# Gating of the hidden-state DMA transposes on the sync queue: waits gathered ahead of a small carrier DMA, with the high and low transposes issued back to back

A Trainium2 kernel in raw Bass, reviewed for correctness before it was run.

## The reference

~~~python
import numpy as np
import jax
import jax.numpy as jnp
def _softmax(x, axis=-1):
    return jax.nn.softmax(x, axis=axis)
def _gelu(x):
    return jax.nn.gelu(x, approximate=True)
def _silu(x):
    return jax.nn.silu(x)
def _sigmoid(x):
    return jax.nn.sigmoid(x)
def _layernorm(x, axis=-1, eps=1e-05):
    m = jnp.mean(x, axis=axis, keepdims=True)
    v = jnp.var(x, axis=axis, keepdims=True)
    return (x - m) / jnp.sqrt(v + eps)
def _scatter_add(tgt, idx, src, axis=0):
    return tgt.at[idx].add(src)
def _segment_sum(src, seg, n):
    return jax.ops.segment_sum(src, seg, n)
kernel_name = 'mk_adj_preln_d2_adj_r2_bc7299'
def setup_inputs(seed: int=0):
    np.random.seed(seed)
    _w = jnp.asarray
    def _rec_inputs():
        import jax
        import jax.numpy as jnp
        _gk = jax.random.key(seed)
        x = -0.001547 + 1.001 * jax.random.normal(jax.random.fold_in(_gk, 1), (128, 128, 256), jnp.float32)
        _w = (1.0 + jnp.arange(128, dtype=jnp.float32)) ** (-0.5)
        _w = _w / _w.mean()
        _pij = jnp.clip(0.0625 * _w[:, None] * _w[None, :], 0.0, 1.0)
        _a = jax.random.uniform(jax.random.fold_in(_gk, 2), (128, 128)) < _pij
        _a = jnp.logical_or(_a, jnp.swapaxes(_a, -1, -2))
        _a = jnp.logical_or(_a, jnp.eye(128, dtype=bool))
        _af = _a.astype(jnp.float32)
        _af = _af * jax.random.uniform(jax.random.fold_in(_gk, 3), (128, 128), jnp.float32, 0.05, 0.237401)
        adj = _af
        return (x, adj)
    x, adj = _rec_inputs()
    def _L0_gnn_setup():
        import jax, jax.numpy as jnp
        import numpy as np
        key = jax.random.key(seed)
        k1, k2, k3, k4 = jax.random.split(key, 4)
        B, D, N = (4, 128, 256)
        scale = 1.0 / np.sqrt(2 * D)
        x = jax.random.normal(k1, (B, D, N), dtype=jnp.float32)
        W1 = jax.random.normal(k2, (D, D), dtype=jnp.float32) * scale
        W2 = jax.random.normal(k3, (D, D), dtype=jnp.float32) * scale
        b = jax.random.normal(k4, (D,), dtype=jnp.float32) * scale
        return {'x': x, 'W1': W1, 'W2': W2, 'b': b}
    _L0_gnn_all = _L0_gnn_setup()
    _L0_gnn_in = {k: v for k, v in _L0_gnn_all.items() if k in ('b',)}
    del _L0_gnn_all
    def _L1_gnn_setup():
        import jax, jax.numpy as jnp
        import numpy as np
        B, N, D, H = (16, 1025, 256, 8)
        LN_EPS = 1e-05
        def _make_mask(key, n):
            n_proto = n - 1
            adj = jax.random.bernoulli(key, 0.03, (n_proto, n_proto)).astype(jnp.float32)
            adj = jnp.clip(adj + adj.T + jnp.eye(n_proto, dtype=jnp.float32), 0.0, 1.0)
            mask = jnp.zeros((n, n), dtype=jnp.float32)
            mask = mask.at[0, :].set(1.0).at[:, 0].set(1.0)
            mask = mask.at[1:, 1:].set(adj)
            return mask
        key = jax.random.key(seed)
        ks = jax.random.split(key, 7)
        s = 1.0 / np.sqrt(D)
        return {'x': jax.random.normal(ks[0], (B, N, D), dtype=jnp.float32), 'w_qkv': jax.random.uniform(ks[1], (D, 3 * D), dtype=jnp.float32, minval=-s, maxval=s), 'w_proj': jax.random.uniform(ks[2], (D, D), dtype=jnp.float32, minval=-s, maxval=s), 'b_proj': jnp.zeros((D,), dtype=jnp.float32), 'ln_gamma': jnp.ones((D,), dtype=jnp.float32), 'ln_beta': jnp.zeros((D,), dtype=jnp.float32), 'attn_mask': _make_mask(ks[3], N)}
    _L1_gnn_all = _L1_gnn_setup()
    _L1_gnn_in = {k: v for k, v in _L1_gnn_all.items() if k in ('w_qkv', 'w_proj', 'b_proj', 'ln_gamma', 'ln_beta')}
    del _L1_gnn_all
    return {'x': x, 'adj': adj, 'L0_gnn_b': _L0_gnn_in['b'], 'L1_gnn_w_qkv': _L1_gnn_in['w_qkv'], 'L1_gnn_w_proj': _L1_gnn_in['w_proj'], 'L1_gnn_b_proj': _L1_gnn_in['b_proj'], 'L1_gnn_ln_gamma': _L1_gnn_in['ln_gamma'], 'L1_gnn_ln_beta': _L1_gnn_in['ln_beta']}
def reference(x, adj, L0_gnn_b, L1_gnn_w_qkv, L1_gnn_w_proj, L1_gnn_b_proj, L1_gnn_ln_gamma, L1_gnn_ln_beta):
    import jax
    import jax.numpy as jnp
    def _L0_gnn_ref(x, W1, W2, b):
        import jax, jax.numpy as jnp
        import numpy as np
        A = jnp.einsum('od,bdn->bon', W1, x)
        C = jnp.einsum('od,bdn->bon', W2, x) + b[None, :, None]
        pre = A[:, :, None, :] + (C - A)[:, :, :, None]
        out = jnp.max(jax.nn.relu(pre), axis=-1)
        return out
    def _L1_gnn_ref(x, w_qkv, w_proj, b_proj, ln_gamma, ln_beta, attn_mask):
        import jax, jax.numpy as jnp
        import numpy as np
        B, N, D, H = (16, 1025, 256, 8)
        LN_EPS = 1e-05
        def _make_mask(key, n):
            n_proto = n - 1
            adj = jax.random.bernoulli(key, 0.03, (n_proto, n_proto)).astype(jnp.float32)
            adj = jnp.clip(adj + adj.T + jnp.eye(n_proto, dtype=jnp.float32), 0.0, 1.0)
            mask = jnp.zeros((n, n), dtype=jnp.float32)
            mask = mask.at[0, :].set(1.0).at[:, 0].set(1.0)
            mask = mask.at[1:, 1:].set(adj)
            return mask
        b, n, d = x.shape
        hd = d // H
        scale = hd ** (-0.5)
        qkv = (x @ w_qkv).reshape(b, n, 3, H, hd).transpose(2, 0, 3, 1, 4)
        q, k, v = (qkv[0], qkv[1], qkv[2])
        attn = jnp.einsum('bhnd,bhmd->bhnm', q, k) * scale
        attn = jnp.where(attn_mask[None, None] == 0, -jnp.inf, attn)
        attn = jax.nn.softmax(attn, axis=-1)
        o = jnp.einsum('bhnm,bhmd->bhnd', attn, v).transpose(0, 2, 1, 3).reshape(b, n, d)
        o = o @ w_proj + b_proj
        mu = jnp.mean(o, axis=-1, keepdims=True)
        var = jnp.mean(jnp.square(o - mu), axis=-1, keepdims=True)
        ln = (o - mu) * jax.lax.rsqrt(var + LN_EPS) * ln_gamma + ln_beta
        return o + ln
    h = jnp.maximum(_layernorm(x, axis=-1), 0.0)
    x = x + _L0_gnn_ref(h, adj, adj, L0_gnn_b)
    h = jnp.maximum(_layernorm(x, axis=-1), 0.0)
    x = x + _L1_gnn_ref(h, L1_gnn_w_qkv, L1_gnn_w_proj, L1_gnn_b_proj, L1_gnn_ln_gamma, L1_gnn_ln_beta, adj)
    return x
_drawn_inputs = setup_inputs
def setup_inputs(seed=0):
    import zlib
    import numpy as np
    out = dict(_drawn_inputs(seed))
    spreads = {'L1_gnn_b_proj': (0.0, 0.1), 'L1_gnn_ln_gamma': (1.0, 0.2), 'L1_gnn_ln_beta': (0.0, 0.1)}
    factors = {}
    for name, (base, spread) in spreads.items():
        noise = np.random.default_rng([zlib.crc32(name.encode()), seed]).standard_normal(out[name].shape)
        drawn = base * np.exp(spread * noise) if base else spread * noise
        out[name] = jnp.asarray(drawn.astype(out[name].dtype))
    for name, factor in factors.items():
        out[name] = (out[name] * factor).astype(out[name].dtype)
    return out
~~~

## The kernel before

This version passed the check below.

~~~python
from contextlib import ExitStack
import numpy as np
import concourse.bass as bass
from concourse import mybir
B, N, D = 128, 128, 256
H, HD = 8, 32
G = 4
STEPS = B // G
P = 128
DC = D // P
HC = P // HD
UNITS = G * DC
STACK = 3 * HD
ROWS = STACK + 2
WS = 16.0
MS = 32.0
MASKED = -1e30
SCALE = float(HD) ** -0.5 / (WS * WS)
EPS = 1e-5
SC_SLOTS = 3
SUM_SEL = 2.0 ** -8
ROW_SEL = 2.0 ** -8
OS = WS * ROW_SEL / SUM_SEL
P_SLOTS = 4
PAIRS = 4 * DC * G * N
DMAS = 3 * HC
ACT_CONST = 4
DVE_CONST = 14 + 2 * HC
def build(nc, x, adj, bias0, w_qkv, w_proj, b_proj, gamma, beta, out):
    F32, F16, BF16 = mybir.dt.float32, mybir.dt.float16, mybir.dt.bfloat16
    ALU, ACT, AX = mybir.AluOpType, mybir.ActivationFunctionType, mybir.AxisListType
    with ExitStack() as ctx:
        def sb(name, shape, dt=F32):
            return ctx.enter_context(nc.sbuf_tensor(name, shape, dt))
        def ps(name, shape, dt=F32):
            return ctx.enter_context(nc.psum_tensor(name, shape, dt))
        def sem(name):
            return ctx.enter_context(nc.semaphore(name))
        adj_sb = sb("adj_sb", [P, N])
        w_sb = sb("w_sb", [P, DC, 3 * D])
        wp_sb = sb("wp_sb", [P, DC, D])
        gamma_sb = sb("gamma_sb", [P, D])
        beta_sb = sb("beta_sb", [P, D])
        bproj_sb = sb("bproj_sb", [P, D])
        bproj_r1 = sb("bproj_r1", [P, D])
        bproj_r2 = sb("bproj_r2", [P, D])
        bias0_sb = sb("bias0_sb", [P, 1])
        w_hi = sb("w_hi", [P, DC, 3 * D], F16)
        w_lo = sb("w_lo", [P, DC, 3 * D], F16)
        adjT_hi = sb("adjT_hi", [P, N], F16)
        adjT_lo = sb("adjT_lo", [P, N], F16)
        mask_q = sb("mask_q", [P, HC, N], BF16)
        mask_k = sb("mask_k", [P, HC, N], BF16)
        bp_parts = sb("bp_parts", [P, 3, D], F16)
        bp_rows = sb("bp_rows", [P, D], F16)
        bias_ones = sb("bias_ones", [P, P], F16)
        identf = sb("identf", [P, P])
        ident16 = sb("ident16", [P, P], F16)
        identb = sb("identb", [P, P], BF16)
        sel_sum = sb("sel_sum", [P, UNITS, HD])
        sel_row = sb("sel_row", [P, UNITS, HC, HD], F16)
        lo_pick = sb("lo_pick", [P, HC, UNITS])
        lo_rows = sb("lo_rows", [P, 1])
        wp_hi = sb("wp_hi", [P, DC, D], F16)
        wp_lo = sb("wp_lo", [P, DC, D], F16)
        mhalf = sb("mhalf", [P, G])
        dve_cell = sb("dve_cell", [P, 2])
        pool_cell = sb("pool_cell", [P, 4])
        x_sb = sb("x_sb", [P, 2, G, D])
        y_sb = sb("y_sb", [P, 2, G, D])
        st1 = sb("st1", [P, G, 6])
        mv1 = sb("mv1", [P, G, 2])
        negm1 = sb("negm1", [P, G])
        ve1 = sb("ve1", [P, G])
        rstd1 = sb("rstd1", [P, G])
        z_sb = sb("z_sb", [P, G, D])
        h_hi = sb("h_hi", [P, G, D], F16)
        h_lo = sb("h_lo", [P, G, D], F16)
        hT = sb("hT", [P, 2, 2, G, DC, N], F16)
        amax = sb("amax", [P, G])
        l0 = sb("l0", [P, 2, G])
        v_sb = sb("v_sb", [P, 2, G, D])
        pairs = sb("pairs", [P, 2, DC, 2, G * N], F16)
        stack = sb("stack", [P, 2, 2, H, G, N], F16)
        smax = sb("smax", [P, H, G])
        crow = sb("crow", [H * G, 2, N], F16)
        p_sb = sb("p_sb", [P, P_SLOTS, HC, N])
        pv_sb = sb("pv_sb", [P, G, DC, N])
        rsum = sb("rsum", [P, N])
        rsum16 = sb("rsum16", [P, N], F16)
        rpair = sb("rpair", [P, N], F16)
        oT = sb("oT", [P, G, DC, N])
        oT_hi = sb("oT_hi", [P, G, DC, N], F16)
        oT_lo = sb("oT_lo", [P, G, DC, N], F16)
        o_sb = sb("o_sb", [P, G, D])
        st2 = sb("st2", [P, G, 6])
        mv2 = sb("mv2", [P, G, 2])
        ve2 = sb("ve2", [P, G])
        rstd2 = sb("rstd2", [P, G])
        t_sb = sb("t_sb", [P, G, D])
        sc_ps = [ps(f"sc_ps{i}", [P, HC, N]) for i in range(SC_SLOTS)]
        a_ps = [ps(f"a_ps{i}", [P, G * N]) for i in range(2)]
        sum_ps = ps("sum_ps", [P, 4, N])
        pv_ps = ps("pv_ps", [P, 2 * DC, N])
        o_ps = ps("o_ps", [P, 2, D])
        core_load = sem("core_load")
        c_load = sem("c_load")
        pool_const = sem("pool_const")
        act_const = sem("act_const")
        dve_const = sem("dve_const")
        adjT_ps = sem("adjT_ps")
        x_loaded = sem("x_loaded")
        stats1 = sem("stats1")
        mv1_ready = sem("mv1_ready")
        norm1 = sem("norm1")
        z_ready = sem("z_ready")
        hhi_ready = sem("hhi_ready")
        hlo_ready = sem("hlo_ready")
        hT_in = sem("hT_in")
        a_psum = sem("a_psum")
        amax_ready = sem("amax_ready")
        l0_ready = sem("l0_ready")
        v_psum = sem("v_psum")
        v_ready = sem("v_ready")
        qk_psum = sem("qk_psum")
        qkhi_ready = sem("qkhi_ready")
        qklo_ready = sem("qklo_ready")
        stacked = [sem(f"stacked{j}") for j in range(DC)]
        s_psum = sem("s_psum")
        smax_ready = sem("smax_ready")
        maxT_psum = sem("maxT_psum")
        chi_ready = sem("chi_ready")
        clo_ready = sem("clo_ready")
        crow_in = sem("crow_in")
        st_psum = sem("st_psum")
        p_ready = sem("p_ready")
        pv_psum = sem("pv_psum")
        pv_ready = sem("pv_ready")
        rsum_ready = sem("rsum_ready")
        rsum16_ready = sem("rsum16_ready")
        rpair_ready = sem("rpair_ready")
        r_psum = sem("r_psum")
        oT_ready = sem("oT_ready")
        ohi_ready = sem("ohi_ready")
        olo_ready = sem("olo_ready")
        o_psum = sem("o_psum")
        o_ready = sem("o_ready")
        stats2 = sem("stats2")
        mv2_ready = sem("mv2_ready")
        norm2 = sem("norm2")
        y_init = sem("y_init")
        y_beta = sem("y_beta")
        y_o = sem("y_o")
        tg_ready = sem("tg_ready")
        y_ready = sem("y_ready")
        stored = sem("stored")
        pool_zero = sem("pool_zero")
        ms_rows = sem("ms_rows")
        xg = x.rearrange("(g b) n d -> g n b d", b=G)
        og = out.rearrange("(g b) n d -> g n b d", b=G)
        def wait(eng, s, value):
            if not isinstance(value, int) or value > 0:
                eng.wait_ge(s, value)
        def pipeline(eng, step):
            step(0, 0, True, False, False, True)
            step(1, 1, True, True, False, True)
            with eng.Fori(2, STEPS - 2, 2) as t:
                step(t, 0, True, True, True, True)
                step(t + 1, 1, True, True, True, True)
            step(STEPS - 2, 0, True, True, True, True)
            step(STEPS - 1, 1, True, True, True, False)
            step(STEPS, 0, False, True, True, False)
            step(STEPS + 1, 1, False, False, True, False)
        block = ctx.enter_context(nc.Block())
        @block.sync
        def _(sp):
            nc.sync.dma_start(x_sb[:, 0], xg[0]).then_inc(x_loaded, 16)
            nc.sync.dma_start(adj_sb[:], adj).then_inc(core_load, 16)
            nc.sync.dma_start(w_sb[:], w_qkv.rearrange("(c p) n -> p c n", p=P)).then_inc(core_load, 16)
            nc.sync.dma_start(wp_sb[:], w_proj.rearrange("(c p) n -> p c n", p=P)).then_inc(c_load, 16)
            nc.sync.dma_start(bias0_sb[:], bias0.rearrange("(p o) -> p o", o=1)).then_inc(c_load, 16)
            for vec, dst in ((gamma, gamma_sb), (beta, beta_sb), (b_proj, bproj_sb)):
                nc.sync.dma_start(dst[:], vec.rearrange("(o d) -> o d", o=1).to_broadcast([P, D])).then_inc(c_load, 16)
            def transpose_h(t, par):
                sp.wait_ge(hhi_ready, G * (t + 1))
                wait(sp, v_psum, 2 * (t - 1))
                nc.sync.dma_start_transpose(hT[:, par, 0].rearrange("p b c n -> p (b c) n"),
                                            h_hi[:].rearrange("p b d -> p (b d)")).then_inc(hT_in, 16)
                sp.wait_ge(hlo_ready, G * (t + 1))
                nc.sync.dma_start_transpose(hT[:, par, 1].rearrange("p b c n -> p (b c) n"),
                                            h_lo[:].rearrange("p b d -> p (b d)")).then_inc(hT_in, 16)
            def step(t, par, a, bc, d, prep):
                if bc:
                    for part, done in enumerate((chi_ready, clo_ready)):
                        sp.wait_ge(done, t)
                        row = stack[STACK + part:STACK + part + 1, 1 - par, 0].rearrange("p h b n -> p (h b) n")
                        nc.sync.dma_start(row, crow[:, part]).then_inc(crow_in, 16)
                if a:
                    for j in range(DC):
                        if j == 0:
                            wait(sp, st_psum, UNITS * (t - 1))
                        both = sp.snap(4 * t + 2 * j + 2) if not isinstance(t, int) else 4 * t + 2 * j + 2
                        wait(sp, qkhi_ready, both)
                        wait(sp, qklo_ready, both)
                        for i in range(HC):
                            head = slice(HD * i, HD * (i + 1))
                            high = bass.AP(pairs[:].tensor, HD * i * PAIRS + 2 * j * G * N,
                                           [[PAIRS, HD], [(2 * DC + 1) * G * N, 2], [1, G * N]])
                            for blk, src in enumerate((high, pairs[head, 0, j], pairs[head, 1, j])):
                                dst = stack[blk * HD:(blk + 1) * HD, par, :, HC * j + i]
                                nc.sync.dma_start(dst.rearrange("p s b n -> p s (b n)"), src).then_inc(stacked[j], 16)
                if prep:
                    transpose_h(t + 1, 1 - par)
            transpose_h(0, 0)
            pipeline(sp, step)
        @block.tensor
        def _(pe):
            pe.wait_ge(core_load, 16 * 2)
            pe.wait_ge(pool_const, 1)
            nc.tensor.transpose(sc_ps[0][:, 0, :], adj_sb[:], identf[:]).then_inc(adjT_ps, 1)
            pe.wait_ge(pool_const, 3)
            pe.wait_ge(act_const, 2)
            pe.wait_ge(dve_const, 3)
            def layer0(t, i):
                pe.wait_ge(qkhi_ready, 4 * t + i + 1)
                pe.wait_ge(qklo_ready, 4 * t + i + 1)
                for k, (w, h) in enumerate(((adjT_hi, h_hi), (adjT_hi, h_lo), (adjT_lo, h_hi))):
                    mm = nc.tensor.matmul(a_ps[i][:], w[:], h[:, 2 * i:2 * i + 2].rearrange("p b d -> p (b d)"),
                                          start=(k == 0), stop=(k == 2))
                mm.then_inc(a_psum, 1)
            def project_qk(t, par, c):
                if c == 0:
                    pe.wait_ge(hT_in, 32 * (t + 1))
                if c < 2:
                    wait(pe, v_ready, 2 * t - 1 + c)
                else:
                    pe.wait_ge(amax_ready, 2 * t + c - 1)
                col = (c % 2) * D + (c // 2) * P
                k = 0
                for w, part in ((w_hi, 0), (w_hi, 1), (w_lo, 0)):
                    for dc in range(DC):
                        mm = nc.tensor.matmul(a_ps[c % 2][:].rearrange("p (b n) -> p b n", b=G), w[:, dc, col:col + P],
                                              hT[:, par, part, :, dc],
                                              start=(k == 0), stop=(k == 5))
                        k += 1
                mm.then_inc(qk_psum, 1)
            def project_v(t, par, i):
                pe.wait_ge(qkhi_ready, 4 * t + 3 + i)
                pe.wait_ge(qklo_ready, 4 * t + 3 + i)
                for bb in range(2):
                    k = 0
                    for part, w in ((0, w_hi), (1, w_hi), (0, w_lo)):
                        for dc in range(DC):
                            mm = nc.tensor.matmul(a_ps[i][:, bb * D:(bb + 1) * D], hT[:, par, part, 2 * i + bb, dc],
                                                  w[:, dc, 2 * D:3 * D], start=(k == 0), stop=(k == 5))
                            k += 1
                mm.then_inc(v_psum, 1)
            def scores(g, par, u):
                j, b = u // G, u % G
                if b == 0:
                    pe.wait_ge(stacked[j], 16 * DMAS * (g + 1))
                if u < SC_SLOTS:
                    wait(pe, p_ready, UNITS * (g - 1) + (8, 6, 7)[u])
                else:
                    pe.wait_ge(smax_ready, UNITS * g + u - SC_SLOTS + 1)
                to = sc_ps[u % SC_SLOTS]
                nc.tensor.matmul(to[:].rearrange("p h n -> p (h n)"), identb[:],
                                 mask_q[:].rearrange("p h n -> p (h n)"), start=True, stop=False, skip_group_check=True)
                for i in range(HC):
                    h = HC * j + i
                    mm = nc.tensor.matmul(to[:, i], stack[0:STACK, par, 0, h, b], stack[0:STACK, par, 1, h, b],
                                          start=False, stop=True, skip_group_check=True)
                mm.then_inc(s_psum, 1)
            def transpose_max(g):
                pe.wait_ge(smax_ready, UNITS * (g + 1))
                wait(pe, rsum_ready, g)
                nc.tensor.transpose(sum_ps[0:H * G, 1, :], smax[:].rearrange("p h b -> p (h b)"),
                                    identf[:]).then_inc(maxT_psum, 1)
            def scores_T(g, par, u):
                b, j = u // DC, u % DC
                if u == 0:
                    pe.wait_ge(crow_in, 32 * (g + 1))
                if u < SC_SLOTS:
                    pe.wait_ge(smax_ready, UNITS * g + 6 + u)
                else:
                    pe.wait_ge(p_ready, UNITS * g + u - SC_SLOTS + 1)
                to = sc_ps[(UNITS + u) % SC_SLOTS]
                nc.tensor.matmul(to[:].rearrange("p h n -> p (h n)"), identb[:],
                                 mask_k[:].rearrange("p h n -> p (h n)"), start=True, stop=False, skip_group_check=True)
                for i in range(HC):
                    h = HC * j + i
                    mm = nc.tensor.matmul(to[:, i], stack[0:ROWS, par, 1, h, b], stack[0:ROWS, par, 0, h, b],
                                          start=False, stop=True, skip_group_check=True)
                mm.then_inc(st_psum, 1)
            def values(g, par, u):
                b, j = u // DC, u % DC
                pe.wait_ge(p_ready, UNITS * g + u + 1)
                if j == 0:
                    if b % 2 == 0:
                        pe.wait_ge(v_ready, 2 * g + b // 2 + 1)
                    wait(pe, pv_ready, G * g + b)
                if u == 0:
                    wait(pe, oT_ready, G * g)
                    wait(pe, rsum_ready, g)
                    pe.wait_ge(clo_ready, g + 1)
                for i in range(HC):
                    h = HC * j + i
                    nc.tensor.matmul(pv_ps[HD * i:HD * (i + 1), j], v_sb[:, par, b, HD * h:HD * (h + 1)],
                                     p_sb[:, u % P_SLOTS, i], start=True, stop=True)
                for i in range(HC):
                    mm = nc.tensor.matmul(sum_ps[HD * i:HD * (i + 1), 0], sel_sum[:, u], p_sb[:, u % P_SLOTS, i],
                                          start=(u == 0), stop=(u == UNITS - 1), skip_group_check=True)
                mm.then_inc(pv_psum, 1)
            def spread(g, b):
                if b == 0:
                    pe.wait_ge(rpair_ready, g + 1)
                    pe.wait_ge(pv_ready, G * (g + 1))
                else:
                    pe.wait_ge(oT_ready, G * g + b)
                for j in range(DC):
                    mm = nc.tensor.matmul(pv_ps[:, j], sel_row[:, b * DC + j].rearrange("p h d -> p (h d)"), rpair[:],
                                          start=True, stop=True)
                mm.then_inc(r_psum, 1)
            def project_o(g, b):
                pe.wait_ge(ohi_ready, G * g + b + 1)
                pe.wait_ge(olo_ready, G * g + b + 1)
                wait(pe, o_ready, G * g + b)
                nc.tensor.matmul(o_ps[:, 0], bias_ones[:], bp_rows[:], start=True, stop=False)
                for k, (o, w) in enumerate(((oT_hi, wp_hi), (oT_hi, wp_lo), (oT_lo, wp_hi))):
                    for j in range(DC):
                        mm = nc.tensor.matmul(o_ps[:, 0], o[:, b, j], w[:, j], start=False, stop=(k == 2 and j == DC - 1))
                mm.then_inc(o_psum, 1)
            ORDER = ("S0 S1 S2 R0 S3 R1 S4 S5 R2 O0 S6 O1 R3 S7 Q0 O2 M0 Q1 O3 "
                     "L0 L1 E0 E1 E2 Q2 P0 P1 Q3 E3 P2 E4 P3 E5 V0 E6 P4 V1 P5 E7 P6 P7").split()
            def step(t, par, a, bc, d, prep):
                if isinstance(t, int) and t == 1:
                    pe.wait_ge(pool_const, 7)
                    pe.wait_ge(act_const, ACT_CONST)
                    pe.wait_ge(dve_const, DVE_CONST)
                    pe.wait_ge(ms_rows, 2)
                for what in ORDER:
                    kind, i = what[0], int(what[1])
                    if kind == "L" and a:
                        layer0(t, i)
                    elif kind == "Q" and a:
                        project_qk(t, par, i)
                    elif kind == "V" and a:
                        project_v(t, par, i)
                    elif kind == "S" and bc:
                        scores(t - 1, 1 - par, i)
                    elif kind == "M" and bc:
                        transpose_max(t - 1)
                    elif kind == "E" and bc:
                        scores_T(t - 1, 1 - par, i)
                    elif kind == "P" and bc:
                        values(t - 1, 1 - par, i)
                    elif kind == "R" and d:
                        spread(t - 2, i)
                    elif kind == "O" and d:
                        project_o(t - 2, i)
            pipeline(pe, step)
        @block.scalar
        def _(act):
            act.wait_ge(adjT_ps, 1)
            nc.scalar.activation(adjT_hi[:], sc_ps[0][:, 0, :], ACT.Copy, scale=WS).then_inc(act_const, 1)
            act.wait_ge(core_load, 16 * 2)
            nc.scalar.activation(w_hi[:], w_sb[:], ACT.Copy, scale=WS).then_inc(act_const, 1)
            def later_constants():
                act.wait_ge(c_load, 16 * 5)
                nc.scalar.activation(wp_hi[:], wp_sb[:], ACT.Copy, scale=WS).then_inc(act_const, 1)
                nc.scalar.activation(bp_parts[:, 0], bproj_sb[:], ACT.Copy).then_inc(act_const, 1)
            def h_high(t, b):
                act.wait_ge(z_ready, G * t + b + 1)
                if b == 0:
                    wait(act, a_psum, 2 * t)
                    wait(act, hT_in, 32 * t)
                nc.scalar.activation(h_hi[:, b], z_sb[:, b], ACT.Relu).then_inc(hhi_ready, 1)
            def layer0_numbers(t, par):
                act.wait_ge(amax_ready, 2 * (t + 1))
                nc.scalar.activation(l0[:, par], amax[:], ACT.Relu, bias=bias0_sb[:, 0:1],
                                     scale=1.0 / WS).then_inc(l0_ready, 1)
            def start_y(g, par, b):
                if b == 0:
                    act.wait_ge(l0_ready, g + 1)
                    wait(act, stored, 16 * (g - 1))
                nc.scalar.activation(y_sb[:, par, b], x_sb[:, par, b], ACT.Identity,
                                     bias=l0[:, par, b:b + 1]).then_inc(y_init, 1)
            def load_x(t, par):
                wait(act, y_init, G * (t - 1))
                nc.scalar.dma_start(x_sb[:, par], xg[t]).then_inc(x_loaded, 16)
            def take_v(t, par, i):
                act.wait_ge(v_psum, 2 * t + i + 1)
                nc.scalar.activation(v_sb[:, par, 2 * i:2 * i + 2].rearrange("p b d -> p (b d)"), a_ps[i][:],
                                     ACT.Copy).then_inc(v_ready, 1)
            def qk_high(t, c):
                act.wait_ge(qk_psum, 4 * t + c + 1)
                if c % 2 == 0:
                    wait(act, stacked[c // 2], 16 * DMAS * t)
                nc.scalar.activation(pairs[:, c % 2, c // 2, c % 2], a_ps[c % 2][:], ACT.Copy).then_inc(qkhi_ready, 1)
            def max_high(g):
                act.wait_ge(maxT_psum, g + 1)
                wait(act, crow_in, 32 * g)
                nc.scalar.activation(crow[:, 0], sum_ps[0:H * G, 1, :], ACT.Copy, scale=-1.0 / MS).then_inc(chi_ready, 1)
            def exps(g, u):
                act.wait_ge(st_psum, UNITS * g + u + 1)
                wait(act, pv_psum, UNITS * g + u - P_SLOTS + 1)
                nc.scalar.activation(p_sb[:, u % P_SLOTS], sc_ps[(UNITS + u) % SC_SLOTS][:], ACT.Exp,
                                     scale=SCALE).then_inc(p_ready, 1)
            def take_pv(g, b):
                act.wait_ge(pv_psum, UNITS * g + DC * (b + 1))
                if b == 0:
                    wait(act, oT_ready, G * g)
                nc.scalar.activation(pv_sb[:, b], pv_ps[:, 0:DC], ACT.Copy).then_inc(pv_ready, 1)
            def o_high(g, b):
                act.wait_ge(oT_ready, G * g + b + 1)
                if b == 0:
                    wait(act, o_psum, G * g)
                nc.scalar.activation(oT_hi[:, b], oT[:, b], ACT.Copy).then_inc(ohi_ready, 1)
            def take_o(g, b):
                act.wait_ge(o_psum, G * g + b + 1)
                if b == 0:
                    wait(act, y_o, G * g)
                    wait(act, tg_ready, G * g)
                nc.scalar.activation(o_sb[:, b], o_ps[:, 0], ACT.Copy, scale=1.0 / (OS * WS)).then_inc(o_ready, 1)
            ORDER = ("T3 C0 C1 O0 C2 O1 Y0 C3 Q0 O2 M0 Y1 Q1 Y2 Y3 X0 E0 L0 "
                     "E1 E2 Q2 A0 O3 Q3 E3 H0 E4 A1 H1 H2 E5 E6 V0 A2 H3 E7 A3 V1").split()
            def step(t, par, a, bc, d, prep):
                for what in ORDER:
                    kind, i = what[0], int(what[1])
                    if kind == "Y" and bc:
                        start_y(t - 1, 1 - par, i)
                    elif kind == "T" and isinstance(t, int) and t == 0:
                        later_constants()
                        load_x(1, 1)
                    elif kind == "L" and a:
                        layer0_numbers(t, par)
                    elif kind == "Q" and a:
                        qk_high(t, i)
                    elif kind == "V" and a:
                        take_v(t, par, i)
                    elif kind == "M" and bc:
                        max_high(t - 1)
                    elif kind == "E" and bc:
                        exps(t - 1, i)
                    elif kind == "A" and bc:
                        take_pv(t - 1, i)
                    elif kind == "O" and d:
                        take_o(t - 2, i)
                    elif kind == "C" and d:
                        o_high(t - 2, i)
                    elif kind == "X" and prep and not (isinstance(t, int) and t == 0):
                        load_x(t + 1, 1 - par)
                    elif kind == "H" and prep:
                        h_high(t + 1, i)
            for b in range(G):
                h_high(0, b)
            pipeline(act, step)
        @block.vector
        def _(dve):
            nc.vector.memset(mhalf[:], -0.5).then_inc(dve_const, 1)
            def stats_x(t, par):
                dve.wait_ge(x_loaded, 16 * (t + 1))
                wait(dve, mv1_ready, G * t)
                for b in range(G):
                    nc.vector.bn_stats(st1[:, b], x_sb[:, par, b]).then_inc(stats1, 1)
            def aggregate_x(t):
                dve.wait_ge(stats1, G * (t + 1))
                wait(dve, norm1, 3 * t)
                nc.vector.memset(dve_cell[:, 0:1], 0.0)
                for b in range(G):
                    nc.vector.bn_aggr(mv1[:, b], st1[:, b]).then_inc(mv1_ready, 1)
            def h_low(t, b):
                dve.wait_ge(hhi_ready, G * t + b + 1)
                if b == 0:
                    wait(dve, a_psum, 2 * t)
                nc.vector.scalar_tensor_tensor(h_lo[:, b], z_sb[:, b], 0.0, h_hi[:, b], ALU.max,
                                               ALU.subtract).then_inc(hlo_ready, 1)
            def layer0_max(t, i):
                dve.wait_ge(a_psum, 2 * t + i + 1)
                if i == 0:
                    wait(dve, l0_ready, t)
                nc.vector.tensor_reduce(amax[:, 2 * i:2 * i + 2], a_ps[i][:].rearrange("p (b d) -> p b d", b=2), AX.X,
                                        ALU.max).then_inc(amax_ready, 1)
            def qk_low(t, c):
                dve.wait_ge(qkhi_ready, 4 * t + c + 1)
                if c % 2 == 0:
                    wait(dve, stacked[c // 2], 16 * DMAS * t)
                nc.vector.tensor_tensor(pairs[:, 1 - c % 2, c // 2, c % 2], a_ps[c % 2][:], pairs[:, c % 2, c // 2, c % 2],
                                        ALU.subtract).then_inc(qklo_ready, 1)
            def row_max(g, u):
                j, b = u // G, u % G
                dve.wait_ge(s_psum, UNITS * g + u + 1)
                if u == 0:
                    wait(dve, maxT_psum, g)
                nc.vector.tensor_reduce(smax[:, HC * j:HC * (j + 1), b], sc_ps[u % SC_SLOTS][:], AX.X,
                                        ALU.max).then_inc(smax_ready, 1)
            def max_low(g):
                dve.wait_ge(chi_ready, g + 1)
                wait(dve, crow_in, 32 * g)
                nc.vector.scalar_tensor_tensor(crow[:, 1], sum_ps[0:H * G, 1, :], -1.0 / MS, crow[:, 0], ALU.mult,
                                               ALU.subtract).then_inc(clo_ready, 1)
            def invert_sums(g, part):
                if part == 0:
                    dve.wait_ge(pv_psum, UNITS * (g + 1))
                    nc.vector.reciprocal(rsum[:], sum_ps[:, 0, :]).then_inc(rsum_ready, 1)
                elif part == 1:
                    dve.wait_ge(rsum_ready, g + 1)
                    nc.vector.tensor_copy(rsum16[:], rsum[:]).then_inc(rsum16_ready, 1)
                else:
                    dve.wait_ge(rsum16_ready, g + 1)
                    wait(dve, r_psum, G * g)
                    nc.vector.scalar_tensor_tensor(rpair[:], rsum16[:], lo_rows[:, 0:1], rsum[:], ALU.mult,
                                                   ALU.add).then_inc(rpair_ready, 1)
            def scale_o(g, b):
                dve.wait_ge(r_psum, G * g + b + 1)
                dve.wait_ge(pv_ready, G * g + b + 1)
                if b == 0:
                    wait(dve, ohi_ready, G * g)
                    wait(dve, olo_ready, G * g)
                nc.vector.tensor_tensor(oT[:, b], pv_ps[:, 0:DC], pv_sb[:, b], ALU.mult).then_inc(oT_ready, 1)
            def stats_o(g, b):
                dve.wait_ge(o_ready, G * g + b + 1)
                nc.vector.bn_stats(st2[:, b], o_sb[:, b]).then_inc(stats2, 1)
            def aggregate_o(g):
                dve.wait_ge(stats2, G * (g + 1))
                wait(dve, norm2, 2 * g)
                wait(dve, tg_ready, G * g)
                nc.vector.memset(dve_cell[:, 1:2], 0.0)
                for b in range(G):
                    nc.vector.bn_aggr(mv2[:, b], st2[:, b]).then_inc(mv2_ready, 1)
            def finish(g, par, i):
                if i == 0:
                    dve.wait_ge(mv2_ready, G * (g + 1))
                    wait(dve, y_ready, G * g)
                if i == 1:
                    dve.wait_ge(norm2, 2 * (g + 1))
                for b in (i // 2 * 2, i // 2 * 2 + 1):
                    if i % 2 == 0:
                        nc.vector.scalar_tensor_tensor(t_sb[:, b], o_sb[:, b], mv2[:, b, 0:1], gamma_sb[:],
                                                       ALU.subtract, ALU.mult).then_inc(tg_ready, 1)
                    else:
                        dve.wait_ge(tg_ready, G * g + b + 1)
                        dve.wait_ge(y_o, G * g + b + 1)
                        nc.vector.scalar_tensor_tensor(y_sb[:, par, b], t_sb[:, b], rstd2[:, b:b + 1],
                                                       y_sb[:, par, b], ALU.mult, ALU.add).then_inc(y_ready, 1)
            ORDER = ("I0 I1 S0 I2 S1 O0 S2 O1 S3 S4 O2 S5 S6 B0 O3 S7 M0 Q0 Q1 "
                     "L0 L1 X0 X1 Q2 Q3 B1 B2 B3 G0 H0 H1 H2 F0 F1 F2 H3 F3").split()
            def step(t, par, a, bc, d, prep):
                for what in ORDER:
                    kind, i = what[0], int(what[1])
                    if kind == "I" and d:
                        invert_sums(t - 2, i)
                    elif kind == "O" and d:
                        scale_o(t - 2, i)
                    elif kind == "B" and d:
                        stats_o(t - 2, i)
                    elif kind == "G" and d:
                        aggregate_o(t - 2)
                    elif kind == "F" and d:
                        finish(t - 2, par, i)
                    elif kind == "S" and bc:
                        row_max(t - 1, i)
                    elif kind == "M" and bc:
                        max_low(t - 1)
                    elif kind == "L" and a:
                        layer0_max(t, i)
                    elif kind == "Q" and a:
                        qk_low(t, i)
                    elif kind == "X" and prep:
                        if i == 0:
                            stats_x(t + 1, 1 - par)
                        else:
                            aggregate_x(t + 1)
                    elif kind == "H" and prep:
                        h_low(t + 1, i)
            def split_core():
                dve.wait_ge(adjT_ps, 1)
                dve.wait_ge(act_const, 1)
                nc.vector.scalar_tensor_tensor(adjT_lo[:], sc_ps[0][:, 0, :], WS, adjT_hi[:], ALU.mult,
                                               ALU.subtract).then_inc(dve_const, 1)
                dve.wait_ge(core_load, 16 * 2)
                dve.wait_ge(act_const, 2)
                nc.vector.scalar_tensor_tensor(w_lo[:], w_sb[:], WS, w_hi[:], ALU.mult,
                                               ALU.subtract).then_inc(dve_const, 1)
            def later_constants():
                nc.vector.memset(bias_ones[:], OS * WS).then_inc(dve_const, 1)
                nc.vector.memset(bp_rows[:], 0.0).then_inc(dve_const, 1)
                for i in range(HC):
                    nc.vector.tensor_scalar(mask_q[:, i], adj_sb[:], 0.0, MASKED, ALU.is_equal,
                                            ALU.mult).then_inc(dve_const, 1)
                for i in range(HC):
                    nc.vector.tensor_scalar(mask_k[:, i], sc_ps[0][:, 0, :], 0.0, MASKED, ALU.is_equal,
                                            ALU.mult).then_inc(dve_const, 1)
                dve.wait_ge(c_load, 16 * 5)
                dve.wait_ge(act_const, 3)
                nc.vector.scalar_tensor_tensor(wp_lo[:], wp_sb[:], WS, wp_hi[:], ALU.mult,
                                               ALU.subtract).then_inc(dve_const, 1)
                dve.wait_ge(pool_const, 7)
                nc.vector.tensor_reduce(lo_rows[:], lo_pick[:].rearrange("p h u -> p (h u)"), AX.X,
                                        ALU.add).then_inc(dve_const, 1)
                dve.wait_ge(act_const, 4)
                nc.vector.tensor_tensor(bproj_r1[:], bproj_sb[:], bp_parts[:, 0], ALU.subtract).then_inc(dve_const, 1)
                dve.wait_ge(dve_const, DVE_CONST - 6)
                nc.vector.tensor_copy(bp_parts[:, 1], bproj_r1[:]).then_inc(dve_const, 1)
                dve.wait_ge(dve_const, DVE_CONST - 5)
                nc.vector.tensor_tensor(bproj_r2[:], bproj_r1[:], bp_parts[:, 1], ALU.subtract).then_inc(dve_const, 1)
                dve.wait_ge(dve_const, DVE_CONST - 4)
                nc.vector.tensor_copy(bp_parts[:, 2], bproj_r2[:]).then_inc(dve_const, 1)
                dve.wait_ge(dve_const, DVE_CONST - 3)
                for i in range(3):
                    nc.vector.tensor_copy(bp_rows[HD * i:HD * i + 1], bp_parts[HD * i:HD * i + 1, i]).then_inc(dve_const, 1)
            stats_x(0, 0)
            aggregate_x(0)
            split_core()
            for b in range(G):
                h_low(0, b)
            later_constants()
            pipeline(dve, step)
        @block.gpsimd
        def _(pool):
            for i, m in enumerate((identf, ident16, identb)):
                nc.gpsimd.memset(m[:], 0.0).then_inc(pool_zero, 1)
                pool.wait_ge(pool_zero, i + 1)
                nc.gpsimd.affine_select(out=m[:], in_=m[:], compare_op=ALU.not_equal, fill=1.0, base=0,
                                        pattern=[[-1, P]], channel_multiplier=1).then_inc(pool_const, 1)
            def carry_waits(cell):
                nc.gpsimd.tensor_tensor(pool_cell[:, cell:cell + 1], pool_cell[:, 0:1], pool_cell[:, 0:1], ALU.add)
            def invert_std_x(t):
                pool.wait_ge(mv1_ready, G * (t + 1))
                wait(pool, z_ready, G * t)
                carry_waits(1)
                nc.gpsimd.tensor_scalar(negm1[:], mv1[:, :, 0], -1.0, 0.0, ALU.mult, ALU.add).then_inc(norm1, 1)
                nc.gpsimd.tensor_scalar(ve1[:], mv1[:, :, 1], 1.0, EPS, ALU.mult, ALU.add).then_inc(norm1, 1)
                pool.wait_ge(norm1, 3 * t + 2)
                nc.gpsimd.tensor_tensor(rstd1[:], ve1[:], mhalf[:], ALU.pow).then_inc(norm1, 1)
            def normalise_x(t, par, b):
                if b == 0:
                    pool.wait_ge(norm1, 3 * t + 3)
                    wait(pool, hhi_ready, G * t)
                    wait(pool, hlo_ready, G * t)
                    carry_waits(2)
                nc.gpsimd.tensor_scalar(z_sb[:, b], x_sb[:, par, b], negm1[:, b:b + 1], rstd1[:, b:b + 1],
                                        ALU.add, ALU.mult).then_inc(z_ready, 1)
            def o_low(g, b):
                pool.wait_ge(ohi_ready, G * g + b + 1)
                if b == 0:
                    wait(pool, o_psum, G * g)
                nc.gpsimd.tensor_tensor(oT_lo[:, b], oT[:, b], oT_hi[:, b], ALU.subtract).then_inc(olo_ready, 1)
            def add_beta(g, par, b):
                if b == 0:
                    pool.wait_ge(y_init, G * (g + 1))
                nc.gpsimd.tensor_tensor(y_sb[:, par, b], y_sb[:, par, b], beta_sb[:], ALU.add).then_inc(y_beta, 1)
            def add_o(g, par, b):
                pool.wait_ge(o_ready, G * g + b + 1)
                if b == 0:
                    pool.wait_ge(y_beta, G * (g + 1))
                nc.gpsimd.tensor_tensor(y_sb[:, par, b], y_sb[:, par, b], o_sb[:, b], ALU.add).then_inc(y_o, 1)
            def normalise_o(g):
                pool.wait_ge(mv2_ready, G * (g + 1))
                wait(pool, y_ready, G * g)
                carry_waits(3)
                nc.gpsimd.tensor_scalar(ve2[:], mv2[:, :, 1], 1.0, EPS, ALU.mult, ALU.add).then_inc(norm2, 1)
                pool.wait_ge(norm2, 2 * g + 1)
                nc.gpsimd.tensor_tensor(rstd2[:], ve2[:], mhalf[:], ALU.pow).then_inc(norm2, 1)
            def store(g, par):
                pool.wait_ge(y_ready, G * (g + 1))
                nc.gpsimd.dma_start(og[g], y_sb[:, par]).then_inc(stored, 16)
            ORDER = ("C0 C1 Y0 C2 C3 B0 Y1 B1 Y2 B2 "
                     "X0 Z0 B3 Z1 Z2 Y3 N0 Z3 D0").split()
            def step(t, par, a, bc, d, prep):
                for what in ORDER:
                    kind, i = what[0], int(what[1])
                    if kind == "C" and d:
                        o_low(t - 2, i)
                    elif kind == "Y" and d:
                        add_o(t - 2, par, i)
                    elif kind == "B" and bc:
                        add_beta(t - 1, 1 - par, i)
                    elif kind == "X" and prep:
                        invert_std_x(t + 1)
                    elif kind == "Z" and prep:
                        normalise_x(t + 1, 1 - par, i)
                    elif kind == "N" and d:
                        normalise_o(t - 2)
                    elif kind == "D" and d:
                        store(t - 2, par)
            def later_constants():
                nc.gpsimd.memset(sel_sum[:], 0.0).then_inc(pool_zero, 1)
                nc.gpsimd.memset(sel_row[:], 0.0).then_inc(pool_zero, 1)
                nc.gpsimd.memset(lo_pick[:], 0.0).then_inc(pool_zero, 1)
                pool.wait_ge(pool_zero, 7)
                v = sel_sum[:].rearrange("p u (r e) -> p u r e", e=UNITS)
                nc.gpsimd.affine_select(out=v, in_=v, compare_op=ALU.not_equal, fill=SUM_SEL, base=0,
                                        pattern=[[1, UNITS], [0, HD // UNITS], [-1, UNITS]],
                                        channel_multiplier=0).then_inc(pool_const, 1)
                for part in range(2):
                    nc.gpsimd.affine_select(out=sel_row[:], in_=sel_row[:], compare_op=ALU.not_equal, fill=ROW_SEL,
                                            base=-UNITS * part, pattern=[[-1, UNITS], [-HD, HC], [0, HD]],
                                            channel_multiplier=1).then_inc(pool_const, 1)
                    pool.wait_ge(pool_const, 5 + part)
                nc.gpsimd.affine_select(out=lo_pick[:], in_=lo_pick[:], compare_op=ALU.not_equal, fill=-1.0, base=-UNITS,
                                        pattern=[[-HD, HC], [-1, UNITS]], channel_multiplier=1).then_inc(pool_const, 1)
                pool.wait_ge(pool_const, 7)
                for par in range(2):
                    nc.gpsimd.memset(stack[STACK:ROWS, par, 1], MS).then_inc(ms_rows, 1)
                    pool.wait_ge(ms_rows, par + 1)
            nc.gpsimd.memset(pool_cell[:], 0.0).then_inc(pool_zero, 1)
            pool.wait_ge(pool_zero, 4)
            pool.wait_ge(dve_const, 1)
            invert_std_x(0)
            for b in range(G):
                normalise_x(0, 0, b)
            later_constants()
            pool.wait_ge(c_load, 16 * 5)
            pipeline(pool, step)
            pool.wait_ge(stored, 16 * STEPS)
_INS = ["x", "adj", "L0_gnn_b", "L1_gnn_w_qkv", "L1_gnn_w_proj", "L1_gnn_b_proj", "L1_gnn_ln_gamma", "L1_gnn_ln_beta"]
def kernel(**inputs):
    import concourse.bacc as bacc
    from concourse.bass_utils import run_bass_kernel_spmd
    nc = bacc.Bacc("TRN2", target_bir_lowering=False, num_devices=1)
    arrays, args = {}, []
    for name in _INS:
        a = np.ascontiguousarray(inputs[name])
        arrays[f"in_{name}"] = a
        args.append(nc.dram_tensor(f"in_{name}", a.shape, mybir.dt.from_np(a.dtype), kind="ExternalInput").ap())
    out = nc.dram_tensor("out", (B, N, D), mybir.dt.float32, kind="ExternalOutput").ap()
    build(nc, *args, out)
    r = run_bass_kernel_spmd(nc, [arrays], core_ids=[0])
    return r.results[0]["out"]
~~~

## The change

Each step turns the two fp16 halves of the normalised activations, `h_hi` and `h_lo`, into `hT` through two DMA transposes on the sync queue. The new version collects every wait those transposes need in one place and lets a four-byte DMA into a scratch cell carry them. The two transposes then follow back to back with no wait of their own. The scratch cell has its own semaphore, `cell_in`, so that successive writes of it stay ordered.

~~~diff
--- before.py
+++ after.py
@@ -65,8 +65,9 @@
         wp_lo = sb("wp_lo", [P, DC, D], F16)
         mhalf = sb("mhalf", [P, G])
         dve_cell = sb("dve_cell", [P, 2])
         pool_cell = sb("pool_cell", [P, 4])
+        sp_cell = sb("sp_cell", [P, 1])
         x_sb = sb("x_sb", [P, 2, G, D])
         y_sb = sb("y_sb", [P, 2, G, D])
         st1 = sb("st1", [P, G, 6])
         mv1 = sb("mv1", [P, G, 2])
@@ -116,8 +117,9 @@
         z_ready = sem("z_ready")
         hhi_ready = sem("hhi_ready")
         hlo_ready = sem("hlo_ready")
         hT_in = sem("hT_in")
+        cell_in = sem("cell_in")
         a_psum = sem("a_psum")
         amax_ready = sem("amax_ready")
         l0_ready = sem("l0_ready")
         v_psum = sem("v_psum")
@@ -181,15 +183,16 @@
             nc.sync.dma_start(bias0_sb[:], bias0.rearrange("(p o) -> p o", o=1)).then_inc(c_load, 16)
             for vec, dst in ((gamma, gamma_sb), (beta, beta_sb), (b_proj, bproj_sb)):
                 nc.sync.dma_start(dst[:], vec.rearrange("(o d) -> o d", o=1).to_broadcast([P, D])).then_inc(c_load, 16)
             def transpose_h(t, par):
+                wait(sp, v_psum, 2 * (t - 1))
                 sp.wait_ge(hhi_ready, G * (t + 1))
-                wait(sp, v_psum, 2 * (t - 1))
-                nc.sync.dma_start_transpose(hT[:, par, 0].rearrange("p b c n -> p (b c) n"),
-                                            h_hi[:].rearrange("p b d -> p (b d)")).then_inc(hT_in, 16)
                 sp.wait_ge(hlo_ready, G * (t + 1))
-                nc.sync.dma_start_transpose(hT[:, par, 1].rearrange("p b c n -> p (b c) n"),
-                                            h_lo[:].rearrange("p b d -> p (b d)")).then_inc(hT_in, 16)
+                wait(sp, cell_in, 16 * t)
+                nc.sync.dma_start(sp_cell[0:1], bias0.rearrange("(p o) -> p o", o=1)[0:1]).then_inc(cell_in, 16)
+                for part, h in enumerate((h_hi, h_lo)):
+                    nc.sync.dma_start_transpose(hT[:, par, part].rearrange("p b c n -> p (b c) n"),
+                                                h[:].rearrange("p b d -> p (b d)")).then_inc(hT_in, 16)
             def step(t, par, a, bc, d, prep):
                 if bc:
                     for part, done in enumerate((chi_ready, clo_ready)):
                         sp.wait_ge(done, t)
~~~

## The check

The check is the build for the chip, then a run in the instruction-level simulator with its race detector on. The run must end, and the outputs must be finite and agree with the reference within bounds. The ways it can end:

A. it passes
B. a data race: two accesses to the same memory (SBUF, PSUM or DRAM) that nothing orders, a PSUM bank conflict among them
C. a semaphore race: a wait that different increments can meet, or an increment or clear that is not ordered with a wait and can change what the wait sees
D. deadlock or hang: instructions wait on each other for ever, whether the build finds the cycle, the simulator stops, or the run times out
E. NaN or inf turns up in an output or on the way
F. wrong values: finite, but they differ from the reference by more than the check allows
G. a read of memory that was never written or still holds another tile's data, or an access out of bounds
H. the build refuses the kernel: no space, an operand or instruction that the hardware rules do not allow, or a check of the builder such as low-precision accumulation
I. the chip stops the program with an error

## The review, before the run

**Sources of the transposes.** ACT writes `h_hi` and DVE writes `h_lo`. SP now waits `hhi_ready >= G*(t+1)` and `hlo_ready >= G*(t+1)` before the cell DMA and both transposes. Those values count four increments per step, so all four slices exist. SP issues in order, so a wait ahead of the cell DMA also holds the DMAs behind it. The unchanged stack code already relies on this: one set of `qkhi_ready`/`qklo_ready` waits covers twelve DMAs.

**Rewriting the sources.** `h_high(t)` waits `hT_in >= 32*t`. `h_low(t, b)` first waits on `hhi_ready`, so it inherits that order. Both transposes of step t-1 must land before either source is rewritten. The PE reads of `h_hi` and `h_lo` are still covered by `a_psum >= 2*t`.

**Destination.** `hT[:, par]` was last read by step t-2. `wait(sp, v_psum, 2 * (t - 1))` covers it, because projections through t-2 give exactly 2(t-1) increments. The wait only moved earlier in the same stream. Readers wait `hT_in >= 32*(t+1)`. Two 16-count DMAs per step match that, and no reader waits for 16 alone. Step t+1's transposes need `hhi_ready` from an ACT instruction that waited for the full 32(t+1), so no later increment can fill an earlier wait.

**Deadlock.** The first transpose now also waits for `hlo_ready`.
- That would matter only if `h_low` depended on the first transpose of the same step.
- `h_low(t+1)` needs ACT's H slices, Pool's Z slices and `a_psum`; none waits above `32*(t+1)` on `hT_in`, which the previous step's pair supplies.
- DVE's H3 stands after F1, which needs `norm2` and `y_o` from Pool. These come from o data of step t-2 and need nothing from this transpose.
- The old code already held SP on the same `hhi_ready`, `v_psum` and `hlo_ready` conditions before leaving `transpose_h`, so SP's later crow and stack DMAs gain no dependency from these.

**`cell_in`.** Call t waits for `16*t`, and t earlier calls gave exactly that. Call 0 skips the wait through the `value > 0` test and call 1 waits 16. Calls 3 to 30 come from the loop with a symbolic value of the kind `32 * t` already uses. Call 31 waits 496 and brings the total to 512. At most one cell DMA is in flight, so successive writes of `sp_cell` are ordered and the wait is unambiguous. No engine reads the cell. The last increment is never waited on, and it is the only DMA in the kernel left so. It touches no shared data, but it could matter if the block's end clears semaphores.

**Operands.** `sp_cell[0:1]` and the sliced `bias0` view are both [1, 1] fp32. The source is a DRAM input, so it is never uninitialised. A [1, 1] DMA uses one engine, but its semaphore still reaches 16 (the Trainium skill, "DMA: Bandwidth & Descriptors").

**Transpose exclusivity.** Both transposes are on SP's queue, hence one stream. The same page warns of two different transposing streams; the ACT loads and Pool stores are plain copies.

**Space.** SBUF use is about 144 KB per partition and there are about 55 semaphores, both well inside the limits.

**Least trusted place.** The four-byte `sp_cell` stands before `h_hi`, `h_lo` and `hT` in allocation order. The same page asks for 32-byte SBUF alignment on a DMA transpose. Without padding, the small tensors ahead (4+4+16+8+16+16+16+16 = 96 bytes) left these buffers aligned, and four more bytes would shift them. An allocator that rounds each tensor to 32 bytes leaves them aligned. No visible line settles this, but rounding is likely given how tiles are padded.

**Numerics.** No arithmetic changed; the same bytes are transposed.

Chances: A 81, B 3, C 3, D 3, E 0.5, F 2, G 1, H 5, I 1.5.
Forecast: A

## The result

The version failed with a semaphore race.

~~~text
SemaphoreRace: The program ends on core 0 but no engine of the core is ordered after these semaphore increments. Wait for each on core 0 before the program ends (a plain Pool drain also waits for Pool's own DMAs):
  semaphore $114 cell_in: SP (I-298) (incremented it to 512)
~~~

## The repair

A later version passed the same check. Against the failing version:

~~~diff
--- before.py
+++ after.py
@@ -66,7 +66,7 @@
         mhalf = sb("mhalf", [P, G])
         dve_cell = sb("dve_cell", [P, 2])
         pool_cell = sb("pool_cell", [P, 4])
-        sp_cell = sb("sp_cell", [P, 1])
+        act_cell = sb("act_cell", [P, 1])
         x_sb = sb("x_sb", [P, 2, G, D])
         y_sb = sb("y_sb", [P, 2, G, D])
         st1 = sb("st1", [P, G, 6])
@@ -118,7 +118,6 @@
         hhi_ready = sem("hhi_ready")
         hlo_ready = sem("hlo_ready")
         hT_in = sem("hT_in")
-        cell_in = sem("cell_in")
         a_psum = sem("a_psum")
         amax_ready = sem("amax_ready")
         l0_ready = sem("l0_ready")
@@ -183,15 +182,6 @@
             nc.sync.dma_start(bias0_sb[:], bias0.rearrange("(p o) -> p o", o=1)).then_inc(c_load, 16)
             for vec, dst in ((gamma, gamma_sb), (beta, beta_sb), (b_proj, bproj_sb)):
                 nc.sync.dma_start(dst[:], vec.rearrange("(o d) -> o d", o=1).to_broadcast([P, D])).then_inc(c_load, 16)
-            def transpose_h(t, par):
-                wait(sp, v_psum, 2 * (t - 1))
-                sp.wait_ge(hhi_ready, G * (t + 1))
-                sp.wait_ge(hlo_ready, G * (t + 1))
-                wait(sp, cell_in, 16 * t)
-                nc.sync.dma_start(sp_cell[0:1], bias0.rearrange("(p o) -> p o", o=1)[0:1]).then_inc(cell_in, 16)
-                for part, h in enumerate((h_hi, h_lo)):
-                    nc.sync.dma_start_transpose(hT[:, par, part].rearrange("p b c n -> p (b c) n"),
-                                                h[:].rearrange("p b d -> p (b d)")).then_inc(hT_in, 16)
             def step(t, par, a, bc, d, prep):
                 if bc:
                     for part, done in enumerate((chi_ready, clo_ready)):
@@ -212,9 +202,6 @@
                             for blk, src in enumerate((high, pairs[head, 0, j], pairs[head, 1, j])):
                                 dst = stack[blk * HD:(blk + 1) * HD, par, :, HC * j + i]
                                 nc.sync.dma_start(dst.rearrange("p s b n -> p s (b n)"), src).then_inc(stacked[j], 16)
-                if prep:
-                    transpose_h(t + 1, 1 - par)
-            transpose_h(0, 0)
             pipeline(sp, step)
         @block.tensor
         def _(pe):
@@ -364,6 +351,7 @@
             pipeline(pe, step)
         @block.scalar
         def _(act):
+            act.wait_ge(pool_zero, 4)
             act.wait_ge(adjT_ps, 1)
             nc.scalar.activation(adjT_hi[:], sc_ps[0][:, 0, :], ACT.Copy, scale=WS).then_inc(act_const, 1)
             act.wait_ge(core_load, 16 * 2)
@@ -378,6 +366,14 @@
                     wait(act, a_psum, 2 * t)
                     wait(act, hT_in, 32 * t)
                 nc.scalar.activation(h_hi[:, b], z_sb[:, b], ACT.Relu).then_inc(hhi_ready, 1)
+            def transpose_h(t, par):
+                wait(act, v_psum, 2 * (t - 1))
+                act.wait_ge(hhi_ready, G * (t + 1))
+                act.wait_ge(hlo_ready, G * (t + 1))
+                nc.scalar.activation(act_cell[:], pool_cell[:, 0:1], ACT.Copy)
+                for part, h in enumerate((h_hi, h_lo)):
+                    nc.scalar.dma_start_transpose(hT[:, par, part].rearrange("p b c n -> p (b c) n"),
+                                                  h[:].rearrange("p b d -> p (b d)")).then_inc(hT_in, 16)
             def layer0_numbers(t, par):
                 act.wait_ge(amax_ready, 2 * (t + 1))
                 nc.scalar.activation(l0[:, par], amax[:], ACT.Relu, bias=bias0_sb[:, 0:1],
@@ -426,7 +422,7 @@
                     wait(act, tg_ready, G * g)
                 nc.scalar.activation(o_sb[:, b], o_ps[:, 0], ACT.Copy, scale=1.0 / (OS * WS)).then_inc(o_ready, 1)
             ORDER = ("T3 C0 C1 O0 C2 O1 Y0 C3 Q0 O2 M0 Y1 Q1 Y2 Y3 X0 E0 L0 "
-                     "E1 E2 Q2 A0 O3 Q3 E3 H0 E4 A1 H1 H2 E5 E6 V0 A2 H3 E7 A3 V1").split()
+                     "E1 E2 Q2 A0 O3 Q3 E3 H0 E4 A1 H1 H2 E5 E6 V0 A2 H3 E7 A3 V1 W0").split()
             def step(t, par, a, bc, d, prep):
                 for what in ORDER:
                     kind, i = what[0], int(what[1])
@@ -455,8 +451,11 @@
                         load_x(t + 1, 1 - par)
                     elif kind == "H" and prep:
                         h_high(t + 1, i)
+                    elif kind == "W" and prep:
+                        transpose_h(t + 1, 1 - par)
             for b in range(G):
                 h_high(0, b)
+            transpose_h(0, 0)
             pipeline(act, step)
         @block.vector
         def _(dve):
~~~

## Which parts matter

Each of these was run through the same check:

- only the part of the repair at lines 186 to 217 (from `def transpose_h(t, par):`) of the failing version: deadlocked ("DeadlockException: Deadlock detected! / simulate(): machine quiescent with 38 timeline(s) still parked — deadlock: /   core 0 I-2256: parked on SemWait { wait: SyncWait { sync_type: semaphore, id: 120, ant_name: Some("qk_psum"), wait_mode: sem_ge_imm, wait_value: Some(1), wait_reg: None }, receive_overhead_ns: 8 }")
- only the part of the repair at lines 367 to 367 (from `act.wait_ge(adjT_ps, 1)`) of the failing version: failed with a semaphore race, as before
- the repair without its part at lines 121 to 121 (from `cell_in = sem("cell_in")`) of the failing version: passed the check
- the repair without its part at lines 367 to 367 (from `act.wait_ge(adjT_ps, 1)`) of the failing version: passed the check
- the repair without its part at lines 429 to 460 (from `"E1 E2 Q2 A0 O3 Q3 E3 H0 E4 A1 H1 H2 E5 E6 V0 A2 H3 E7 A3 V1").split()`) of the failing version: deadlocked ("DeadlockException: Deadlock detected! / simulate(): machine quiescent with 38 timeline(s) still parked — deadlock: /   core 0 I-2257: parked on SemWait { wait: SyncWait { sync_type: semaphore, id: 119, ant_name: Some("qk_psum"), wait_mode: sem_ge_imm, wait_value: Some(1), wait_reg: None }, receive_overhead_ns: 8 }")

## Why

The fault is the new DMA `nc.sync.dma_start(sp_cell[0:1], ...).then_inc(cell_in, 16)` together with the only wait on its semaphore, `wait(sp, cell_in, 16 * t)`. That wait stands before the DMA of the same call. Each call therefore waits for the calls before it, and nothing waits for the last one.

The count is short. `transpose_h(0, 0)` runs once before `pipeline(sp, step)`. Inside the pipeline the call is `transpose_h(t + 1, 1 - par)` under `prep`, and `prep` is true for steps 0 to `STEPS - 2`, which is 0 to 30. That makes 32 calls, t = 0 to 31, and 32 × 16 = 512 increments.

The highest wait is in the call with t = 31: 16 × 31 = 496. That call then raises `cell_in` from 496 to 512. The message reports exactly this: `semaphore $114 cell_in: SP (I-298) (incremented it to 512)`. No engine reads `sp_cell`, so no data dependency supplies the missing wait.

SP does go on to issue two transposes, and PE waits for all of their `hT_in` increments. That does not count as a wait for the cell DMA. The checker found no engine ordered after the 512.

The kernel's other DMAs each have a final waiter. `hT_in` is waited at `32 * (t + 1)`, `crow_in` at `32 * (g + 1)`, `stacked[j]` at `16 * DMAS * (g + 1)`, `x_loaded` at `16 * (t + 1)`. The output stores are closed by `pool.wait_ge(stored, 16 * STEPS)` after Pool's pipeline.

The repair removes the fault by removing the DMA: `transpose_h` and its two calls leave SP, and no increment of `cell_in` remains. The carrier becomes `nc.scalar.activation(act_cell[:], pool_cell[:, 0:1], ACT.Copy)`, which increments nothing. This is a cure of the race, since there is no cell DMA left whose completion needs a wait.

The runs of parts sort the lines.
- The SP part alone (lines 186 to 217) deadlocked. It takes away the transposes without replacing them. In PE's code `project_qk` with c = 0 waits `hT_in` before the matmuls that increment `qk_psum`. In ACT's code `qk_high` waits `qk_psum`, value 1 in the message. With no transpose issued, `hT_in` stays at 0, PE stops, and ACT is parked behind it. This is a missing producer, not a cycle.
- The repair without lines 429 to 460, which hold the `W0` entry, its branch and `transpose_h(0, 0)` on ACT, stopped at the same wait for the same reason. These lines restore the transposes; they do not treat the race.
- Deleting `cell_in = sem("cell_in")` is irrelevant: the repair passes with the unused semaphore kept.
- `act.wait_ge(pool_zero, 4)` is irrelevant too. Alone it leaves the race, and the repair passes without it. Pool waits `pool_zero >= 4` before it normalises, and ACT's `h_high` waits `z_ready`, so the memset of `pool_cell` is already ordered.

A smaller candidate repair is one line after `pipeline(sp, step)`: `sp.wait_ge(cell_in, 16 * STEPS)`, the counterpart of Pool's wait on `stored`. It is not run. The message asks for just such a wait.

The evidence does not settle whether the failing version's outputs agree with the reference, because the passing version issues the transposes from ACT instead of SP. It also does not show the failing version's outputs.

## On a chip

Nothing shown measures harm on a chip, and no output byte depends on `sp_cell`; steps 31 to 33 still run after the last cell DMA is issued, so its increment would very probably land in time. A possible risk is an increment that lands after the program has ended and leaves `cell_in` off zero for a later user. The Trainium skill, "DMA: Bandwidth & Descriptors", asks that a DMA semaphore be 0 at first use, but the link to this kernel is inference.

## The review in hindsight

The review found the cause and chose another letter. It counted "Call 31 waits 496 and brings the total to 512" and wrote: "The last increment is never waited on, and it is the only DMA in the kernel left so." The step that went wrong follows: "It touches no shared data, but it could matter if the block's end clears semaphores." It gave the absence of shared data more weight than the open increment. It named the program's end as a way the increment could matter, did not pursue it, and gave C 3.

The code gave a hint. Pool ends with `pool.wait_ge(stored, 16 * STEPS)`, though no engine reads the output afterwards, so the passing version already waited for a completion that guards no later access by an engine, although the output itself has to be complete when the program ends. A sole exception to that pattern, found by counting, together with the wording of letter C, "an increment or clear that is not ordered with a wait", pointed to C.

The least trust went to alignment behind the four-byte cell. The repair puts `act_cell`, of the same shape, in the same place and passes, so that worry was empty for this check. The tracing of the `h_hi`, `h_lo` and `hT` waits found no race there, and the message names none.

## What to carry to other kernels

For every semaphore that a DMA raises, compare the final total of its increments with the highest value any engine waits for. If the wait stands before a DMA's increment in a repeated body, as in "wait for the earlier calls, then issue", the last increment is left open unless a wait elsewhere covers it, and then it needs a wait after the loop (for Pool's own DMAs a plain Pool drain also serves). This holds even for a DMA whose data nobody reads: the checker requires some engine to be ordered after its completion before the program ends. A carrier that raises no semaphore, such as the engine instruction in the repair, leaves no increment open; whether its waits also hold back the DMAs behind it has to be checked separately.
